# A change to a kernel

A Trainium2 kernel in raw Bass. Each change is traced through the code before it is run; then its result is given, and at the end why.

## The inputs

The reference program's inputs, by name, type and shape:

~~~text
x: float32 [8, 2048, 64]
adj: int32 [2048, 2048]
L0_gnn_W: float32 [64, 64]
L0_gnn_a: float32 [128, 2048]
L1_gnn_Wh: float32 [4, 64, 64]
L1_gnn_bh: float32 [4, 64]
L1_gnn_Wo: float32 [64, 256]
L1_gnn_bo: float32 [64]
L1_gnn_gamma: float32 [64]
L1_gnn_beta: float32 [64]
L2_gnn_weight: float32 [64, 64]
L2_gnn_a: float32 [128, 1]
L3_gnn_W: float32 [64, 64]
L3_gnn_a: float32 [128]
~~~

## The kernel

This version passes the check below. Parts that the changes do not touch are left out, as marked.

~~~python
import concourse.bass as bass
from concourse import mybir
from contextlib import ExitStack
F32 = mybir.dt.float32
F32R = mybir.dt.float32r
BF16 = mybir.dt.bfloat16
I32 = mybir.dt.int32
ALU = mybir.AluOpType
ACT = mybir.ActivationFunctionType
X_AXIS = mybir.AxisListType.X
B, N, D = 8, 2048, 64
P = 128
NB = N // P
H = 4
BANK = 512
NC = N // BANK
HALF = N // 2
# ... lines 18 to 21 left out
GAT2, ADD1, ADD2 = H, H + 1, H + 2
SLOPES = {ADD1: 0.01, ADD2: 0.2}
CH = NB // NC
AHEAD = 8
TAIL = 8
GAP = 8
END_GAP = 9
SLOTS = 4
RING = 4
PROJ = {GAT2: 0, 0: 1, 1: 0, 2: 1, 3: 0}
class Row:
    def __init__(self, unit, t, hn, k):
        self.unit, self.t, self.hn, self.k = unit, t, hn, k
        self.gat = unit <= GAT2
        self.odd, self.pair, self.place = k % 2 == 1, k // 2, k % NB
class Segment:
    def __init__(self, order, carried, ahead, tasks):
        self.first = AHEAD if carried else 0
        self.rows, self.tasks = [], {}
        self.blocks = sum(2 for pair in order if pair)
        k = n_gat = n_add = act_tiles = dve_tiles = 0
        if ahead:
            order = order + pairs_of(GAT2, 2)[:AHEAD // 2]
        for pair in order:
# ... lines 46 to 48 left out
            unit, hn, first = pair
# ... lines 50 to 61 left out
        blocks = [r for r in self.rows if r]
        for before, row in zip([None] + blocks, blocks):
            row.slot_user, row.before = row.k - RING, before
        own = [r for r in blocks if r.k < self.blocks]
# ... lines 66 to 71 left out
        for step, name, unit, c in tasks:
            self.tasks.setdefault(step, []).append((name, unit, c))
        assert all(k == "before" or int(k) in self.steps for k in self.tasks), self.tasks.keys()
# ... lines 75 to 79 left out
        row = self.row(step)
# ... lines 81 to 85 left out
    def row_of(self, unit, t):
        return [r for r in self.rows if r and r.unit == unit and r.t == t and r.k < self.blocks][0]
    def tally(self, *names):
        return sum(name in names for tasks in self.tasks.values() for name, _, _ in tasks)
def pairs_of(unit, hn):
    return [(unit, hn, t) for t in range(0, NB, 2)]
def at(order, unit, t):
    rows = [(pair[0], pair[2] + r) if pair else None for pair in order for r in range(2 if pair else 1)]
    return rows.index((unit, t))
# ... lines 95 to 109 stand in the diff
    return pairs_of(GAT2, 2) + heads[0:8] + pairs_of(ADD1, 0) + heads[8:32] + pairs_of(ADD2, 0)
def main_loop():
    order = loop_order()
# ... lines 113 to 138 stand in the diff
    tasks = []
    a1, a2 = NB + END_GAP, 2 * (NB + END_GAP)
    for c in range(NC):
        n = CH * c
        names = ("la", "lb", "lc", "ld", "xt", "h", "r")
        times = (10, 11, 12, 13, 14, 14.5, 15) if c < NC - 1 else (10, 10, 11, 11, 12, 12, 12)
        tasks += [(n + time, name, ADD1 if name in ("xt", "h", "r") else GAT2, c) for name, time in zip(names, times)]
        rb, xt, h = (11, 12, 12.5) if c < NC - 1 else (10, 11, 11)
        tasks += [(a1 + n + 10, "ra", ADD1, c), (a1 + n + rb, "rb", ADD1, c)]
        tasks += [(a1 + n + xt, "xt", ADD2, c), (a1 + n + h, "h", ADD2, c)]
        tasks += [(a1 + (17, 18, 21, 24)[c], "r", ADD2, c)]
        tasks += [(a2 + n + 10, "ra", ADD2, c), (a2 + n + 10, "rb", ADD2, c)]
    return Segment(order, True, False, tasks)
PROLOGUE, LOOP, EPILOGUE = prologue(), main_loop(), epilogue()
class Count:
    def __init__(self, sem, each):
        self.sem, self.each, self.n, self.batch = sem, each, 0, None
    def value(self, n=None):
        n = self.n if n is None else n
        return n if self.batch is None else self.batch * self.each + n
def enter_loop(counts, b):
    for c in counts:
        c.batch, c.start = b, c.n
def leave_loop(counts):
    for c in counts:
        assert c.n - c.start == c.each, (c.sem, c.n - c.start, c.each)
        c.batch, c.n = None, c.start + (B - 1) * c.each
# ... lines 166 to 174 left out
def stand_alone_wait(eng, sem, value, gates):
    eng.wait_ge(sem, value)
    eng.sem_inc(gates, 1)
def center(nc, dve, x, sums, groups):
    drain_link(dve)
    nc.vector.tensor_reduce(sums, x, axis=X_AXIS, op=ALU.add)
# ... lines 181 to 183 left out
def variance(nc, dve, x, sq, var, var_ready):
# ... lines 185 to 187 left out
    nc.vector.tensor_reduce(var, sq, axis=X_AXIS, op=ALU.add)
    drain_link(dve)
    nc.vector.tensor_scalar(var, var, 1.0 / D, EPS, ALU.mult, ALU.add).then_inc(var_ready, 1)
def spread(v, groups):
    return v.unsqueeze(2).to_broadcast([P, groups, D])
def gated_sum_layer(nc, x, xt, adj, w, at, x1, mask, ident, half_power, shut_by, out_sem):
    BD = B * D
# ... lines 195 to 197 left out
    ACCS = 5
    ctx = ExitStack()
    with ctx:
        def sb(name, shape, dt):
            return ctx.enter_context(nc.sbuf_tensor(name, shape, dt))
        def ps(name):
            return ctx.enter_context(nc.psum_tensor(name, [P, BANK], F32))
        def sem(name):
            return ctx.enter_context(nc.semaphore(name))
        xtp = sb("xtp", [P, PAIRS, N + 1], F32)
        w2 = sb("w2", [P, P], F32)
        hn = sb("hn", [P, NB, BD], F32)
# ... lines 210 to 226 left out
        xt_in = [sem(f"xt_in{c}") for c in range(NC)]
# ... lines 228 to 247 left out
        block = ctx.enter_context(nc.Block())
        xn = x.rearrange("b (k p) d -> p k b d", p=P)
        x1n = x1.rearrange("b (k p) d -> p k b d", p=P)
        @block.sync
        def _(sp):
            sp.wait_ge(cleared, 2)
            sp.dma_start(w2[0:D, 0:D], w).then_inc(w_in, 16)
            sp.dma_start(w2[D:P, D:P], w).then_inc(w_in, 16)
            for c in range(NC):
                for pair in range(PAIRS):
                    first, end = max(1, c * BANK), (c + 1) * BANK
                    sp.dma_start(xtp[:, pair, 1 + first:1 + end], xt[pair, :, first:end]).then_inc(xt_in[c], 16)
            for k in range(NB):
                for half in range(2):
                    if k >= 1:
                        sp.wait_ge(adj_used, 2 * k + half - 1)
# ... lines 264 to 266 left out
        def _(pool):
# ... lines 268 to 272 left out
            nc.gpsimd.memset(ident[:], 0.0).then_inc(id_ready, 1)
# ... lines 274 to 281 left out
        def _(pe):
            pe.wait_ge(w_in, 32)
            pe.wait_ge(id_ready, 5)
            for k in range(NB):
# ... lines 286 to 289 left out
                for pair in range(PAIRS):
                    last = nc.tensor.matmul(ph[:, pair * P:(pair + 1) * P],
                                            xtp[:, pair, 1 + k * P:1 + (k + 1) * P], w2[:],
                                            start=True, stop=True)
                last.then_inc(h_ready, 1)
                if k >= 1:
                    pe.wait_ge(rest_ready, k)
                for pair in range(PAIRS):
                    last = nc.tensor.matmul(pshift[:, pair * P:(pair + 1) * P],
                                            xtp[:, pair, k * P:(k + 1) * P], w2[:],
                                            start=True, stop=True)
                last.then_inc(hs_ready, 1)
                pe.wait_ge(hn_copied, k + 1)
                last = nc.tensor.matmul(psum[:], ones[:], hn[:, k, :], start=(k == 0), stop=(k == NB - 1))
            last.then_inc(sum_ready, 1)
            for j in range(NB):
                pe.wait_ge(adj_used, 2 * j + 2)
                pe.wait_ge(parts_ready, j + 1)
                for i in range(JOUTER):
                    for part in range(3):
                        last = nc.tensor.matmul(acc[i][:], mask[:, j, i * P:(i + 1) * P],
                                                parts[:, part, j, :], start=(j == 0 and part == 0),
                                                stop=(j == NB - 1 and part == 2))
                    if j == NB - 1:
                        last.then_inc(acc_ready, 1)
            for i in range(JOUTER, NB):
                if i >= ACCS:
                    pe.wait_ge(acc_read, i - ACCS + 1)
                for j in range(NB):
                    for part in range(3):
                        last = nc.tensor.matmul(acc[i % ACCS][:], mask[:, j, i * P:(i + 1) * P],
                                                parts[:, part, j, :], start=(j == 0 and part == 0),
                                                stop=(j == NB - 1 and part == 2))
                last.then_inc(acc_ready, 1)
        @block.scalar
        def _(act):
# ... lines 326 to 329 left out
            for k in range(2):
                act.dma_start(xb[:, k, :].rearrange("p (b d) -> p b d", b=B), xn[:, k]).then_inc(blk_in[k], 16)
                act.dma_start(ab[:, k, :], at[k * P:(k + 1) * P, :]).then_inc(blk_in[k], 16)
            for k in range(NB):
                act.wait_ge(h_ready, k + 1)
                nc.scalar.copy(hn[:, k, :], ph[:]).then_inc(hn_copied, 1)
                act.wait_ge(hs_ready, k + 1)
                nc.scalar.copy(parts[:, 0, k, :], pshift[:]).then_inc(part1, 1)
            act.wait_ge(sum_ready, 1)
            nc.scalar.copy(hsum[:], psum[:]).then_inc(sum_copied, 1)
            for k in range(NB):
# ... lines 341 to 347 left out
                act.dma_start(x1n[:, k, B], t1[:, k % 2, 0:D]).then_inc(stored[k % 2], 16)
                if k + 2 < NB:
# ... lines 350 to 352 left out
                    act.dma_start(ab[:, k % 2, :], at[(k + 2) * P:(k + 3) * P, :]).then_inc(blk_in[k % 2], 16)
# ... lines 354 to 356 left out
        def _(dve):
            for k in range(NB):
# ... lines 359 to 364 left out
                nc.vector.tensor_tensor(r, pshift[:], parts[:, 0, k, :], ALU.subtract).then_inc(rest_ready, 1)
# ... lines 366 to 371 left out
            def finish_block(i):
                t3 = t1[:, i % 2, :].rearrange("p (b d) -> p b d", b=B)
                dve.wait_ge(pow_done, i + 1)
                nc.vector.tensor_tensor(t3, t3, spread(st[:, 2, :], B), ALU.mult).then_inc(x1_ready, 1)
            for i in range(NB):
# ... lines 377 to 386 left out
                nc.vector.tensor_tensor(t2[:].rearrange("p (b d) -> p b d", b=B),
                                        acc[i % ACCS][:].rearrange("p (b d) -> p b d", b=B), a2,
                                        ALU.mult).then_inc(acc_read, 1)
# ... lines 390 to 419 left out
def attention_layers(nc, x1, out, whd, bh, wod, bo, gamma, beta, w2, a2, w3, a3,
                     mask, ident, half_power, shut_by):
    ctx = ExitStack()
    with ctx:
        def sb(name, shape, dt):
            return ctx.enter_context(nc.sbuf_tensor(name, shape, dt))
        def sem(name):
            return ctx.enter_context(nc.semaphore(name))
        xin = sb("xin", [P, 2, CH, D], F32)
        xb = sb("xb", [P, NB, D], F32)
        xz = sb("xz", [P, N], F32)
        xt = xz[0:D, :]
        zt = xz[:].rearrange("p (i k n) -> p i k n", i=2, k=2)
        xc = xz[D:P, 0:BANK]
        y = sb("y", [P, NB, D], F32)
        tmp = sb("tmp", [P, CH, D], F32)
        z = sb("z", [P, NB, H * D], F32)
        ha = [sb(f"ha{i}", [P, N], F32R) for i in range(2)]
        hb = [sb(f"hb{i}", [P, N], F32R) for i in range(2)]
        hn = [sb(f"hn{i}", [P, NB, D], F32) for i in range(3)]
        rows = sb("rows", [P, RING, N], F32)
        sr = sb("sr", [P, N], F32)
        pt = sb("pt", [P, NB, SLOTS, P], F32)
        ot = sb("ot", [P, P], F32)
        ob = sb("ob", [P, 2, D], F32)
        shut = sb("shut", [P, P], BF16)
# ... lines 446 to 456 stand in the diff
        bet = sb("bet", [P, D], F32)
        st = sb("st", [P, 3, NB], F32)
        ls = sb("ls", [P, 2, NB], F32)
        rt = sb("rt", [P, NB], F32)
        av = y[D:P, 0:4, :]
        wa = y[D:P, 4:5, :]
        pss = ctx.enter_context(nc.psum_tensor("pss", [P, N], F32))
        tp = [ctx.enter_context(nc.psum_tensor(f"tp{i}", [P, BANK], F32)) for i in range(2)]
        po = ctx.enter_context(nc.psum_tensor("po", [P, BANK], F32))
        px = ctx.enter_context(nc.psum_tensor("px", [P, BANK], F32))
        gates = sem("gates")
        const_in = sem("const_in")
        slopes_set = sem("slopes_set")
        xin_in = [sem(f"xin_in{c}") for c in range(2)]
        xb_in = sem("xb_in")
        x_done = sem("x_done")
        x_out = sem("x_out")
        x_ready = sem("x_ready")
        xn_psum = sem("xn_psum")
        xn_ready = sem("xn_ready")
        xt_psum = sem("xt_psum")
        xt_ready = sem("xt_ready")
        z_ready = sem("z_ready")
# ... lines 480 to 487 stand in the diff
        right_psum = sem("right_psum")
        sr_ready = sem("sr_ready")
        scores_ready = sem("scores_ready")
        lift_ready = sem("lift_ready")
        mr_ready = sem("mr_ready")
        scores_read = sem("scores_read")
        exp_ready = sem("exp_ready")
# ... lines 495 to 505 left out
        block = ctx.enter_context(nc.Block())
        CONSTS = 10
        ROWS = LOOP.blocks
        PAIRS = LOOP.pairs
        TASKS = LOOP.tally
        @block.sync
        def _(sp):
            for tile, src in (
                (wh, whd.rearrange("h c n -> c h n")),
                (wo[:], wod.rearrange("(k p) n -> p k n", p=P)),
                (wl[D:P, 0, 0:D], w2),
                (wl[D:P, 1, 0:D], w3),
                (av[:, 0:2, :], a2.rearrange("(o s d) -> o s d", o=1, s=2).to_broadcast([D, 2, D])),
                (av[:, 2:4, :], a3.rearrange("(o s d) -> o s d", o=1, s=2).to_broadcast([D, 2, D])),
                (bhs[:], bh.rearrange("(o h) d -> o h d", o=1).to_broadcast([P, H, D])),
                (bos[:], bo.rearrange("(o d) -> o d", o=1).to_broadcast([P, D])),
                (gam[:], gamma.rearrange("(o d) -> o d", o=1).to_broadcast([P, D])),
# ... lines 523 to 550 stand in the diff
                sp.wait_ge(x_done, (B - 1) * NC + c + 1)
                sp.dma_start(dst[:, blocks, :], xb[:, blocks, :]).then_inc(x_out, 16)
# ... lines 553 to 558 stand in the diff
            xb_c = Count(xb_in, 16)
            copied_c = Count(back_copied, PAIRS)
            rc_c = Count(rc_ready, PAIRS)
            sr_c = Count(sr_ready, TASKS("r"))
            tr_c = Count(tr_ready, ROWS * NC)
            mr_c = Count(mr_ready, LOOP.adds)
            counts = (norms, xb_c, copied_c, rc_c, sr_c, tr_c, mr_c)
            def wait(count, n=None):
                stand_alone_wait(pool, count.sem, count.value(n), gates)
            def run_task(name, unit, c):
                blocks = slice(c * CH, (c + 1) * CH)
                yc, xbc, rstd = y[:, blocks, :], xb[:, blocks, :], st[:, 2, blocks]
                if name in ("lb", "ld", "rb"):
                    norms.n += 1
                    wait(norms)
                    nc.gpsimd.tensor_tensor(rstd, st[:, 1, blocks], half_power[:, 0:CH], ALU.pow)
                    drain_link(pool)
                if name == "lb":
                    nc.gpsimd.tensor_tensor(yc, yc, spread(rstd, CH), ALU.mult)
                    drain_link(pool)
                    nc.gpsimd.tensor_tensor(yc, yc, each(gam), ALU.mult)
# ... lines 580 to 586 left out
                elif name in ("ld", "rb"):
                    nc.gpsimd.tensor_tensor(xbc, xbc, spread(rstd, CH), ALU.mult)\
                      .then_inc(x_done if unit == ADD2 else x_ready, 1)
# ... lines 590 to 593 left out
            def mask_row(row):
                if row.t == 0:
                    wait(sr_c)
# ... lines 597 to 600 left out
                wait(tr_c, tr_c.n + NC * (row.slot_user + 1))
                masked = nc.gpsimd.tensor_tensor(rows[:, row.slot, :], sr[:], mask[:, row.t, :], ALU.add)
                if row.unit == ADD2:
                    drain_link(pool)
                    own = rows[:, row.slot, row.t * P:(row.t + 1) * P]
                    masked = nc.gpsimd.tensor_tensor(own, own, shut[:], ALU.add)
                masked.then_inc(mr_ready, 1)
            def finish(row):
                p, unit, pair = row.pair, row.unit, slice(row.t - 1, row.t + 1)
# ... lines 610 to 614 left out
                if not row.gat:
                    nc.gpsimd.tensor_tensor(dst, ob[:], scales, ALU.mult).then_inc(out_done, 1)
# ... lines 617 to 619 left out
                bias = (bhs[:, unit, :] if unit < H else bos[:]).unsqueeze(1).to_broadcast([P, 2, D])
                nc.gpsimd.tensor_tensor(dst, dst, bias, ALU.add).then_inc(out_done, 1)
            def run_segment(segment):
# ... lines 623 to 633 left out
                rc_c.n += segment.pairs
                tr_c.n += NC * segment.blocks
                mr_c.n += segment.adds
            run_segments(pool, counts, run_segment)
        @block.tensor
        def _(pe):
            xin_c = [Count(xin_in[c], 32) for c in range(2)]
            xr_c = Count(x_ready, TASKS("xt"))
# ... lines 642 to 648 stand in the diff
            read_c = Count(scores_read, ROWS * 2)
            exp_c = Count(exp_ready, ROWS)
            copied = {"act": Count(pt_act, LOOP.act_tiles), "dve": Count(pt_dve, LOOP.dve_tiles)}
# ... lines 652 to 658 stand in the diff
                stand_alone_wait(pe, count.sem, count.value(n), gates)
            def wait_copy(row, q):
                count = copied[row.copier[q]]
                wait(count, count.n + row.count[q] + 1)
            def px_free():
                if px_copied[0] is not None:
                    wait(px_copied[0])
            def px_used(count):
                count.n += 1
                px_copied[0] = count
            def run_task(name, unit, c):
                cols = slice(c * BANK, (c + 1) * BANK)
                if name == "xn":
                    px_free()
                    xin_c[c % 2].n += 16
                    wait(xin_c[c % 2])
                    for q in range(CH):
                        last = nc.tensor.transpose(px[0:D, q * P:(q + 1) * P], xin[:, c % 2, q, :], ident[:])
                    last.then_inc(xn_psum, 1)
                    px_used(xn_c)
                elif name == "xt":
                    px_free()
                    xr_c.n += 1
                    wait(xr_c)
                    for q in range(CH):
                        last = nc.tensor.transpose(px[0:D, q * P:(q + 1) * P], xb[:, c * CH + q, :], ident[:])
                    last.then_inc(xt_psum, 1)
                    px_used(xt_c)
                elif name in ("z0", "z1"):
                    k = int(name[1])
                    px_free()
                    if k == 0:
                        z_c.n += 1 if c else (H - 1) * NC + 1
                        wait(z_c)
                    for q in range(CH):
                        last = nc.tensor.transpose(px[:, q * P:(q + 1) * P],
                                                   z[:, c * CH + q, k * P:(k + 1) * P], ident[:])
                    last.then_inc(zt_psum, 1)
# ... lines 697 to 717 stand in the diff
                    px_free()
                    wait(xt_c)
                    for q in range(CH):
# ... lines 721 to 728 stand in the diff
                    for q in range(CH):
                        k = c * CH + q
                        last = nc.tensor.transpose(px[:, q * P:(q + 1) * P],
                                                   rt[:, k:k + 1].to_broadcast([P, P]), ident[:])
                    last.then_inc(right_psum, 1)
                    px_used(sr_c)
# ... lines 735 to 741 stand in the diff
                    for c in range(half * NC // 2, (half + 1) * NC // 2):
                        cols = slice(c * BANK, (c + 1) * BANK)
                        moving = ha[i][:, cols]
                        nc.tensor.matmul(pss[:, cols], ha[i][:, rows_t], moving, start=True, stop=False)
                        last = nc.tensor.matmul(pss[:, cols], hb[i][:, rows_t], moving, start=False, stop=True)
                    last.then_inc(scores_ready, 1)
            def turn(row, q):
                if q >= 2:
                    wait_copy(row, q - 2)
                elif row.before:
                    wait_copy(row.before, q + 2)
                for r in range(CH):
                    jb = CH * q + r
                    last = nc.tensor.transpose(tp[q % 2][:, r * P:(r + 1) * P],
                                               rows[:, row.slot, jb * P:(jb + 1) * P], ident[:])
                last.then_inc(tr_ready, 1)
            def turn_back(row):
                wait(ot_c, ot_c.n + row.pair + 1)
                px_free()
                nc.tensor.transpose(px[:, 0:P], ot[:], ident[:]).then_inc(back_ready, 1)
                px_used(back_c)
            def sum_values(row, half):
                first = (row.k - 1) % SLOTS
                for q in (2 * half, 2 * half + 1):
                    wait_copy(row, q)
                if half == 0 and (row.pair or ot_c.n):
                    wait(ot_c, ot_c.n + row.pair)
                for r in range(half * NB // 2, (half + 1) * NB // 2):
                    for side in range(2):
                        last = nc.tensor.matmul(
                            po[side * D:(side + 1) * D, 0:P], hn[row.hn][:, r, :], pt[:, r, first + side, :],
                            start=(r == 0), stop=(r == NB - 1))
                if half == 1:
                    last.then_inc(pv_ready, 1)
            def run_segment(segment):
                for task in segment.tasks.get("before", ()):
                    run_task(*task)
                for s in segment.steps:
# ... lines 780 to 784 left out
                    if row and row.t == 0:
                        wait(hn_c)
                    if turned:
                        wait(exp_c, exp_c.n + turned.k + 1)
# ... lines 789 to 801 left out
                exp_c.n += segment.blocks
                ot_c.n += segment.pairs
                read_c.n += 2 * segment.blocks
                copied["act"].n += segment.act_tiles
                copied["dve"].n += segment.dve_tiles
            pe.wait_ge(const_in, 16 * CONSTS)
            pe.wait_ge(slopes_set, 1)
            run_segments(pe, counts, run_segment)
        @block.scalar
        def _(act):
            xn_c = Count(xn_psum, TASKS("xn"))
# ... lines 813 to 818 stand in the diff
            lr_c = Count(lr_ready, TASKS("h"))
            read_c = Count(scores_read, ROWS * 2)
            tr_c = Count(tr_ready, ROWS * NC)
# ... lines 822 to 828 stand in the diff
                count.n += 1
                wait(count)
            def run_task(name, unit, c):
                cols = slice(c * BANK, (c + 1) * BANK)
                blocks = slice(c * CH, (c + 1) * CH)
                if name == "xn":
                    next_of(xn_c)
                    nc.scalar.copy(xt[:, cols], px[0:D, :]).then_inc(xn_ready, 1)
                elif name == "xt":
                    next_of(xt_c)
                    nc.scalar.copy(xc, px[0:D, :]).then_inc(xt_ready, 1)
                elif name in ("z0", "z1"):
# ... lines 841 to 861 stand in the diff
                    nc.scalar.mul(sr[:, cols], px[:], SLOPES[unit]).then_inc(sr_ready, 1)
            where = [None]
            def hn_of(unit):
                return [r.hn for r in where[0].rows if r and r.unit == unit][0]
            def copy_tile(row, q):
                if not row or row.copier[q] != "act":
                    return
                if row.pair >= 2 or pv_c.n:
                    wait(pv_c, pv_c.n + row.pair - 1)
                wait(tr_c, tr_c.n + NC * row.k + q + 1)
                nc.scalar.copy(pt[:, CH * q:CH * (q + 1), row.k % SLOTS, :],
                               tp[q % 2][:].rearrange("p (j n) -> p j n", n=P)).then_inc(pt_act, 1)
            def take_sums(row):
                if row.pair or back_c.n:
                    wait(back_c, back_c.n + row.pair)
                wait(pv_c, pv_c.n + row.pair + 1)
                nc.scalar.copy(ot[:], po[:, 0:P]).then_inc(ot_ready, 1)
            def take_back(row):
                if row.pair or out_c.n:
                    wait(out_c, out_c.n + row.pair)
                wait(back_c, back_c.n + row.pair + 1)
                nc.scalar.copy(ob[:].rearrange("p r n -> p (r n)"),
                               px[:, 0:P]).then_inc(back_copied, 1)
            def lift_row(row, half):
                slope = SLOPES[row.unit]
                cols = slice(half * HALF, (half + 1) * HALF)
                if row.t == 0 and half == 0:
                    wait(lr_c)
                    wait(sr_c)
                wait(read_c, read_c.n + 2 * (row.k - 1) + half + 1)
                nc.scalar.activation(pss[:, cols], sr[:, cols], ACT.Relu, scale=(1.0 - slope) / slope,
                                     bias=ls[:, row.unit - ADD1, row.t:row.t + 1]).then_inc(lift_ready, 1)
            def run_segment(segment):
# ... lines 895 to 897 left out
                for s in segment.steps:
# ... lines 899 to 907 left out
                    if row:
                        wait(read_c, read_c.n + 2 * row.k + 2)
# ... lines 910 to 917 left out
                    copy_tile(turned, 3)
                    if segment.odd(s - 4):
                        take_sums(segment.odd(s - 4))
                read_c.n += 2 * segment.blocks
                tr_c.n += NC * segment.blocks
                pv_c.n += segment.pairs
                back_c.n += segment.pairs
                out_c.n += segment.pairs
# ... lines 926 to 933 stand in the diff
            mr_c = Count(mr_ready, LOOP.adds)
            tr_c = Count(tr_ready, ROWS * NC)
# ... lines 936 to 942 stand in the diff
            def next_of(count):
                count.n += 1
                wait(count)
            def run_task(name, unit, c):
                cols = slice(c * BANK, (c + 1) * BANK)
                blocks = slice(c * CH, (c + 1) * CH)
# ... lines 949 to 969 stand in the diff
                    nc.vector.scalar_tensor_tensor(out=yc, in0=yc, scalar=0.2, in1=yc, op0=ALU.mult,
                                                   op1=ALU.max)
                    center(nc, dve, yc, sums, CH)
                elif name == "lb":
                    variance(nc, dve, yc, sq, var, var_ready)
                elif name == "lc":
                    next_of(mid_c)
                    center(nc, dve, xbc, sums, CH)
                elif name in ("ld", "rb"):
                    variance(nc, dve, xbc, sq, var, var_ready)
                elif name == "ra":
                    wait(out_c, out_c.n + where[0].row_of(unit, CH * (c + 1) - 1).pair + 1)
# ... lines 982 to 984 left out
            def masked_scores(row, half):
                cols = slice(half * HALF, (half + 1) * HALF)
                scores = rows[:, row.slot, cols]
                if half == 0:
                    if not row.gat:
                        wait(mr_c, mr_c.n + row.nth + 1)
                    elif row.slot_user >= 0 or tr_c.n:
                        wait(tr_c, tr_c.n + NC * (row.slot_user + 1))
                else:
                    drain_link(dve)
                count = scores_c if row.gat else lift_c
                wait(count, count.n + 2 * row.nth + half + 1)
# ... lines 997 to 1000 left out
            def copy_tile(row, q):
                if not row or row.copier[q] != "dve":
                    return
                if row.pair >= 2 or pv_c.n:
                    wait(pv_c, pv_c.n + row.pair - 1)
                wait(tr_c, tr_c.n + NC * row.k + q + 1)
                nc.vector.tensor_copy(pt[:, CH * q:CH * (q + 1), row.k % SLOTS, :],
                                      tp[q % 2][:].rearrange("p (j n) -> p j n", n=P)).then_inc(pt_dve, 1)
            def bend_block(row):
                part = z[:, row.t + 1 - CH:row.t + 1, row.unit * D:(row.unit + 1) * D]
                wait(out_c, out_c.n + row.pair + 1)
                nc.vector.scalar_tensor_tensor(out=part, in0=part, scalar=0.2, in1=part, op0=ALU.mult,
                                               op1=ALU.max).then_inc(z_ready, 1)
            def invert_sums(row):
                pair = slice(row.place - 1, row.place + 1)
                wait(exp_c, exp_c.n + row.k + 1)
                nc.vector.reciprocal(rc[:, pair], rs[:, pair]).then_inc(rc_ready, 1)
# ... lines 1018 to 1045 left out
            for k in range(2):
                for side in range(2):
# ... lines 1048 to 1051 left out
                    last = nc.vector.tensor_reduce(wl[D:P, k, D + side:D + side + 1], wa, axis=X_AXIS, op=ALU.add)
            last.then_inc(slopes_set, 1)
            run_segments(dve, counts, run_segment)
def build(nc, x, xt, adj, w0, a0, whd, bh, wod, bo, gamma, beta, w2, a2, w3, a3, out):
    x1 = nc.dram_tensor("x1", [B + 1, N, D], F32).ap()
    with ExitStack() as ctx:
        mask = ctx.enter_context(nc.sbuf_tensor("mask", [P, NB, N], BF16))
        shut_by = ctx.enter_context(nc.sbuf_tensor("shut_by", [P, NB], F32))
        ident = ctx.enter_context(nc.sbuf_tensor("ident", [P, P], F32))
        half_power = ctx.enter_context(nc.sbuf_tensor("half_power", [P, NB], F32))
        gated_sum_layer(nc, x, xt, adj, w0, a0, x1, mask, ident, half_power, shut_by, None)
        attention_layers(nc, x1, out, whd, bh, wod, bo, gamma, beta, w2, a2, w3, a3,
                         mask, ident, half_power, shut_by)
def kernel(x, adj, L0_gnn_W, L0_gnn_a, L1_gnn_Wh, L1_gnn_bh, L1_gnn_Wo, L1_gnn_bo, L1_gnn_gamma,
           L1_gnn_beta, L2_gnn_weight, L2_gnn_a, L3_gnn_W, L3_gnn_a):
    import numpy as np
    import concourse.bacc as bacc
    from concourse.bass_utils import run_bass_kernel_spmd as run
    def c(v):
        return np.ascontiguousarray(v)
    x = np.asarray(x)
    wh = np.asarray(L1_gnn_Wh).transpose(0, 2, 1)
    wo = np.asarray(L1_gnn_Wo).T
    arrays = {
        "x": c(x),
        "xt": c(x.transpose(0, 2, 1).reshape(B // 2, 2 * D, N)),
# ... lines 1078 to 1086 stand in the diff
        "w2": c(L2_gnn_weight),
        "a2": c(np.asarray(L2_gnn_a).reshape(-1)),
        "w3": c(L3_gnn_W),
        "a3": c(L3_gnn_a),
    }
    nc = bacc.Bacc("TRN2", target_bir_lowering=False, num_devices=1, dynamic_dma_scratch_size=1024)
    args = [nc.dram_tensor(f"in_{n}", a.shape, mybir.dt.from_np(a.dtype), kind="ExternalInput").ap()
            for n, a in arrays.items()]
    out = nc.dram_tensor("out_0", [B, N, D], F32, kind="ExternalOutput").ap()
# ... lines 1096 to 1098 left out
~~~

## The check

Each version is built for the chip and then run in the instruction-level simulator with its race detector on. The run must end, and the outputs must be finite and agree with the reference within bounds. A version can fail by a data race, a semaphore race, a deadlock, NaN or inf, wrong values, a read of memory that it has not written, or a refusal by the build. The simulator fills memory that was never written with NaN and refuses most reads of bytes that still belong to an earlier tile. The race detector takes semaphore waits and drains, with what follows from them, as order. Queue order serves between TensorE's matmuls and transposes, except in the row-tile case below; on another engine it does not order a compute instruction's write after an earlier compute instruction's read, whatever the distance. It also counts as data races, when nothing orders them, two engines on one PSUM bank and 32-partition quadrant, reads included; two matmuls from different row tiles of one tiling mode into one bank and quadrant; and two Pool instructions in which different Q7 cores both read or both write the same 16 partitions, the cores being counted from each operand's start partition. A wait on an engine's compute instruction covers its earlier compute instructions. Most reads of SBUF or PSUM bytes last written under another tensor's name are refused, padding included.

## Change 1, to the kernel above

~~~diff
--- before.py
+++ after.py
@@ -95,15 +95,15 @@
 def prologue():
     order = [pair for u, hn in ((0, 1), (1, 2), (2, 1), (3, 2)) for pair in pairs_of(u, hn)] + [None] * GAP
     tasks = [("before", "xn", 0, c) for c in range(NC)]
-    tasks += [("before", name, 0, c) for c in range(NC) for name in ("proj", "hn")]
+    tasks += [("before", name, 0, g) for g in range(2) for name in ("proj", "hn")]
     for u in range(H - 1):
-        for c in range(NC):
-            tasks += [(NB * u + 3 + 3 * c, "proj", u + 1, c), (NB * u + 4 + 3 * c, "hn", u + 1, c)]
+        for g in range(2):
+            tasks += [(NB * u + 4 + 5 * g, "proj", u + 1, g), (NB * u + 5 + 5 * g, "hn", u + 1, g)]
     end = NB * H
-    tasks += [(end - 4, "z0", GAT2, 0), (end - 3, "z1", GAT2, 0), (end - 1, "z0", GAT2, 1), (end - 0.5, "z1", GAT2, 1)]
-    tasks += [(end, "proj", GAT2, 0), (end + 3, "z0", GAT2, 2), (end + 3.5, "z1", GAT2, 2), (end + 4, "hn", GAT2, 0)]
-    tasks += [(end + n, name, GAT2, c) for c, n in ((1, 5), (2, 6)) for name in ("proj", "hn")]
-    tasks += [(end + GAP - 1, name, GAT2, 3) for name in ("z0", "z1", "proj", "hn")]
+    tasks += [(end - 4, "z0", GAT2, 0), (end - 3, "z1", GAT2, 0), (end - 1, "z0", GAT2, 1), (end, "z1", GAT2, 1)]
+    tasks += [(end + 1, "proj", GAT2, 0), (end + 3, "z0", GAT2, 2), (end + 4, "z1", GAT2, 2), (end + 5, "hn", GAT2, 0)]
+    tasks += [(end + GAP - 1, name, GAT2, 3) for name in ("z0", "z1")]
+    tasks += [(end + GAP - 1, name, GAT2, 1) for name in ("proj", "hn")]
     return Segment(order, False, True, tasks)
 def loop_order():
     heads = [pair for u, hn in ((0, 1), (1, 2), (2, 1), (3, 2)) for pair in pairs_of(u, hn)]
@@ -113,26 +113,22 @@
     tasks = []
     for c in range(NC):
         n = CH * c
-        xn, proj, hn = ((8, 9, 9.5), (10, 10.5, 11), (11.5, 12, 13), (13.5, 14, 15))[c]
-        tasks += [(xn, "xn", 0, c), (proj, "proj", 0, c), (hn, "hn", 0, c)]
+        tasks += [((8, 9, 10, 11.5)[c], "xn", 0, c)]
         tasks += [(10 + n, "la", GAT2, c), (11 + n, "lb", GAT2, c), (13 + n, "lc", GAT2, c), (14 + n, "ld", GAT2, c)]
         tasks += [(15.5 + n, "xt", ADD1, c), (16 + n, "h", ADD1, c), (17 + n, "r", ADD1, c)]
-        tasks += [(36 + 2 * c, "proj", 1, c), (37 + 2 * c, "hn", 1, c)]
-        tasks += [(50 + 3 * c, "proj", 2, c), (51 + 3 * c, "hn", 2, c)]
-        tasks += [(68 + 3 * c, "proj", 3, c), (69 + 3 * c, "hn", 3, c)]
         for unit in (ADD1, ADD2):
             end = at(order, unit, n + CH - 1)
             tasks += [(end + 7, "ra", unit, c), (end + 8, "rb", unit, c)]
-        tasks += [(80 + 2 * c, "xt", ADD2, c), (81 + 2 * c, "h", ADD2, c), (81.5 + 2 * c, "r", ADD2, c)]
-    end = [at(order, H - 1, CH * c + CH - 1) for c in range(NC)]
-    last = end[NC - 1]
-    tasks += [(end[0] + 8, "z0", GAT2, 0), (end[0] + 8.5, "z1", GAT2, 0)]
-    tasks += [(end[1] + 8, "z0", GAT2, 1), (end[1] + 8.5, "z1", GAT2, 1), (last + 1, "proj", GAT2, 0)]
-    tasks += [(last + 4, "z0", GAT2, 2), (last + 4.5, "z1", GAT2, 2), (last + 5, "hn", GAT2, 0)]
-    tasks += [(last + 6, "proj", GAT2, 1), (last + 6.5, "hn", GAT2, 1)]
-    tasks += [(last + 8, "proj", GAT2, 2), (last + 8.5, "hn", GAT2, 2)]
-    tasks += [(last + 10, "z0", GAT2, 3), (last + 10.5, "z1", GAT2, 3)]
-    tasks += [(last + 12, "proj", GAT2, 3), (last + 12.5, "hn", GAT2, 3)]
+        xt = (53, 59, 71, 81)[c]
+        tasks += [(xt, "xt", ADD2, c), (xt + 1, "h", ADD2, c), (xt + 2, "r", ADD2, c)]
+    for unit, times in ((0, (9.5, 11, 12, 13)), (1, (22, 23, 26, 27)), (2, (51, 52, 57, 58)), (3, (69, 70, 75, 76))):
+        for g in range(2):
+            tasks += [(times[2 * g], "proj", unit, g), (times[2 * g + 1], "hn", unit, g)]
+    last = at(order, H - 1, NB - 1)
+    tasks += [(last - 4, "z0", GAT2, 0), (last - 3, "z1", GAT2, 0), (last, "z0", GAT2, 1), (last + 1, "z1", GAT2, 1)]
+    tasks += [(last + 2, "proj", GAT2, 0), (last + 4, "z0", GAT2, 2), (last + 5, "hn", GAT2, 0)]
+    tasks += [(last + 6, "z1", GAT2, 2), (last + 8, "z0", GAT2, 3), (last + 9, "z1", GAT2, 3)]
+    tasks += [(last + 10, "proj", GAT2, 1), (last + 11, "hn", GAT2, 1)]
     return Segment(order, True, True, tasks)
 def epilogue():
     order = pairs_of(GAT2, 2) + [None] * END_GAP + pairs_of(ADD1, 0) + [None] * END_GAP + pairs_of(ADD2, 1)
@@ -446,11 +442,11 @@
         nm = sb("nm", [P, NB, 2], F32)
         rs = sb("rs", [P, NB], F32)
         rc = sb("rc", [P, NB], F32)
-        whf = sb("whf", [P, H * 2 * D], F32)
-        wh = whf[0:D, :].rearrange("p (h n) -> p h n", h=H)
-        hf = whf[D:P, :]
-        wo = sb("wo", [P, 2, 2 * D], F32)
-        wl = sb("wl", [P, 2, D + 2], F32)
+        wts = sb("wts", [P, H * D], F32)
+        wh = wts[0:D, :].rearrange("p (h n) -> p h n", h=H)
+        wl = wts[:, 0:2 * (D + 2)].rearrange("p (k n) -> p k n", k=2)
+        wo = sb("wo", [P, 2, D], F32)
+        hc = sb("hc", [P, BANK], F32)
         bhs = sb("bhs", [P, H, D], F32)
         bos = sb("bos", [P, D], F32)
         gam = sb("gam", [P, D], F32)
@@ -480,8 +476,10 @@
         zt_psum = sem("zt_psum")
         zt_ready = sem("zt_ready")
         proj_psum = sem("proj_psum")
-        h1_ready = sem("h1_ready")
-        h2_ready = sem("h2_ready")
+        hc_ready = sem("hc_ready")
+        high_ready = sem("high_ready")
+        low_ready = sem("low_ready")
+        halves_in = sem("halves_in")
         hn_psum = sem("hn_psum")
         hn_ready = sem("hn_ready")
         lr_ready = sem("lr_ready")
@@ -523,28 +521,55 @@
                 (bet[:], beta.rearrange("(o d) -> o d", o=1).to_broadcast([P, D])),
             ):
                 sp.dma_start(tile, src).then_inc(const_in, 16)
+            low_c = Count(low_ready, TASKS("proj"))
+            read_c = Count(xn_psum, NC)
+            done_c = Count(x_done, NC)
+            sent_c = Count(x_out, 16 * NC)
+            counts = (low_c, read_c, done_c, sent_c)
+            def wait(count):
+                stand_alone_wait(sp, count.sem, count.value(), gates)
+            def mirror_halves(unit, g):
+                ha_u, hb_u = ha[PROJ[unit]], hb[PROJ[unit]]
+                low_c.n += 1
+                wait(low_c)
+                for chunk, own, other in ((2 * g, slice(0, D), slice(D, P)), (2 * g + 1, slice(D, P), slice(0, D))):
+                    cols = slice(chunk * BANK, (chunk + 1) * BANK)
+                    sp.dma_start(hb_u[other, cols].bitcast(F32), ha_u[own, cols].bitcast(F32)).then_inc(halves_in, 16)
+                    sp.dma_start(ha_u[other, cols].bitcast(F32), hb_u[own, cols].bitcast(F32)).then_inc(halves_in, 16)
+            def load_chunk(src, c):
+                read_c.n += 1
+                wait(read_c)
+                sp.dma_start(xin[:, c % 2], src[:, c % NC * CH:(c % NC + 1) * CH, :]).then_inc(xin_in[c % 2], 16)
             src = x1[0].rearrange("(k p) d -> p k d", p=P)
             for c in range(2):
                 sp.dma_start(xin[:, c], src[:, c * CH:(c + 1) * CH, :]).then_inc(xin_in[c], 16)
             sp.dma_start(xb[:], src).then_inc(xb_in, 16)
             for c in range(2, NC + 2):
-                src = x1[c // NC].rearrange("(k p) d -> p k d", p=P)
-                sp.wait_ge(xn_psum, c - 1)
-                sp.dma_start(xin[:, c % 2], src[:, c % NC * CH:(c % NC + 1) * CH, :]).then_inc(xin_in[c % 2], 16)
+                load_chunk(x1[c // NC].rearrange("(k p) d -> p k d", p=P), c)
+            for unit in range(H + 1):
+                for g in range(2):
+                    mirror_halves(unit, g)
             with sp.Fori(0, B - 1) as b:
+                enter_loop(counts, b)
                 for c in range(2, NC + 2):
-                    src = x1[bass.ds(b + 1 + c // NC, 1)].rearrange("o (k p) d -> p (o k) d", p=P)
-                    stand_alone_wait(sp, xn_psum, b * NC + NC + c - 1, gates)
-                    sp.dma_start(xin[:, c % 2], src[:, c % NC * CH:(c % NC + 1) * CH, :])\
-                      .then_inc(xin_in[c % 2], 16)
+                    load_chunk(x1[bass.ds(b + 1 + c // NC, 1)].rearrange("o (k p) d -> p (o k) d", p=P), c)
+                    if c == 3:
+                        mirror_halves(0, 0)
+                mirror_halves(0, 1)
+                for unit in range(1, H + 1):
+                    for g in range(2):
+                        mirror_halves(unit, g)
                 dst = out[bass.ds(b, 1)].rearrange("o (k p) d -> p (o k) d", p=P)
                 for c in range(NC):
                     blocks = slice(c * CH, (c + 1) * CH)
-                    stand_alone_wait(sp, x_done, b * NC + c + 1, gates)
+                    done_c.n += 1
+                    wait(done_c)
                     sp.dma_start(dst[:, blocks, :], xb[:, blocks, :]).then_inc(x_out, 16)
-                stand_alone_wait(sp, x_out, b * (16 * NC) + 16 * NC, gates)
+                sent_c.n += 16 * NC
+                wait(sent_c)
                 sp.dma_start(xb[:], x1[bass.ds(b + 1, 1)].rearrange("o (k p) d -> p (o k) d", p=P))\
                   .then_inc(xb_in, 16)
+                leave_loop(counts)
             dst = out[B - 1].rearrange("(k p) d -> p k d", p=P)
             for c in range(NC):
                 blocks = slice(c * CH, (c + 1) * CH)
@@ -553,6 +578,7 @@
             sp.wait_ge(x_out, B * 16 * NC)
             for c in range(2):
                 sp.wait_ge(xin_in[c], 16 * (2 * B + 1))
+            sp.wait_ge(halves_in, 128 * (H + 1) * B)
         @block.gpsimd
         def _(pool):
             norms = Count(var_ready, TASKS("lb", "ld", "rb"))
@@ -642,7 +668,8 @@
             xn_c = Count(xn_ready, TASKS("xn"))
             xt_c = Count(xt_ready, TASKS("xt"))
             zt_c = Count(zt_ready, TASKS("z0", "z1"))
-            h2_c = Count(h2_ready, TASKS("proj"))
+            hc_c = Count(hc_ready, TASKS("proj"))
+            halves_c = Count(halves_in, 64 * TASKS("proj"))
             hn_c = Count(hn_ready, TASKS("hn", "h"))
             lr_c = Count(lr_ready, TASKS("h"))
             sr_c = Count(sr_ready, TASKS("r"))
@@ -652,7 +679,7 @@
             back_c = Count(back_copied, PAIRS)
             ot_c = Count(ot_ready, PAIRS)
             z_c = Count(z_ready, H * NC)
-            counts = (*xin_c, xr_c, xn_c, xt_c, z_c, zt_c, h2_c, hn_c, lr_c, sr_c, read_c, exp_c, copied["act"],
+            counts = (*xin_c, xr_c, xn_c, xt_c, z_c, zt_c, hc_c, halves_c, hn_c, lr_c, sr_c, read_c, exp_c, copied["act"],
                       copied["dve"], back_c, ot_c)
             px_copied = [None]
             def wait(count, n=None):
@@ -697,21 +724,27 @@
                     px_used(zt_c)
                 elif name == "proj":
                     px_free()
-                    if unit == GAT2:
-                        wait(zt_c)
-                        for k in range(2):
-                            last = nc.tensor.matmul(px[:], wo[:, k, :], zt[:, c % 2, k, :],
-                                                    start=(k == 0), stop=(k == 1))
-                    else:
-                        wait(xn_c)
-                        last = nc.tensor.matmul(px[:], wh[:, unit, :], xt[:, cols], start=True, stop=True)
+                    wait(zt_c if unit == GAT2 else xn_c)
+                    for q in range(CH):
+                        own = slice(q * P, (q + 1) * P)
+                        for k in range(2 if unit == GAT2 else 1):
+                            for side in range(2):
+                                if unit == GAT2:
+                                    weights, moving = wo[:, k, :], zt[:, side, k, own]
+                                else:
+                                    first = (2 * c + side) * BANK + q * P
+                                    weights, moving = wh[:, unit, :], xt[:, first:first + P]
+                                last = nc.tensor.matmul(px[side * D:(side + 1) * D, own], weights, moving,
+                                                        start=(k == 0), stop=(k == 1 or unit != GAT2))
                     last.then_inc(proj_psum, 1)
-                    px_used(h2_c)
+                    px_used(hc_c)
+                    halves_c.n += 64
                 elif name == "hn":
                     px_free()
-                    for q in range(CH):
-                        last = nc.tensor.transpose(px[:, q * D:(q + 1) * D], hf[:, q * P:(q + 1) * P],
-                                                   ident[D:P, D:P])
+                    wait(hc_c)
+                    for q in range(2 * CH):
+                        side, block = slice(q // CH * D, (q // CH + 1) * D), slice(q % CH * P, (q % CH + 1) * P)
+                        last = nc.tensor.transpose(px[:, q * D:(q + 1) * D], hc[side, block], ident[side, side])
                     last.then_inc(hn_psum, 1)
                     px_used(hn_c)
                 elif name == "h":
@@ -721,8 +754,8 @@
                         last = nc.tensor.matmul(px[:, q * (D + 2):(q + 1) * (D + 2)], xc[:, q * P:(q + 1) * P],
                                                 wl[D:P, unit - ADD1, :], start=True, stop=True)
                     last.then_inc(hn_psum, 1)
-                    px_used(lr_c)
-                    hn_c.n += 1
+                    lr_c.n += 1
+                    px_used(hn_c)
                 elif name == "r":
                     px_free()
                     wait(lr_c)
@@ -735,7 +768,7 @@
             def dot_products(row):
                 i, rows_t = PROJ[row.unit], slice(row.t * P, (row.t + 1) * P)
                 if row.t == 0:
-                    wait(h2_c)
+                    wait(halves_c)
                 for half in range(2):
                     if row.k:
                         wait(read_c, read_c.n + 2 * (row.k - 1) + half + 1)
@@ -813,6 +846,8 @@
             xt_c = Count(xt_psum, TASKS("xt"))
             zt_c = Count(zt_psum, TASKS("z0", "z1"))
             proj_c = Count(proj_psum, TASKS("proj"))
+            hc_c = Count(hc_ready, TASKS("proj"))
+            low_c = Count(low_ready, TASKS("proj"))
             hn_c = Count(hn_psum, TASKS("hn", "h"))
             right_c = Count(right_psum, TASKS("r"))
             sr_c = Count(sr_ready, TASKS("r"))
@@ -822,7 +857,7 @@
             pv_c = Count(pv_ready, PAIRS)
             back_c = Count(back_ready, PAIRS)
             out_c = Count(out_done, PAIRS)
-            counts = (xn_c, xt_c, zt_c, proj_c, hn_c, right_c, sr_c, lr_c, read_c, tr_c, pv_c, back_c, out_c)
+            counts = (xn_c, xt_c, zt_c, proj_c, hc_c, low_c, hn_c, right_c, sr_c, lr_c, read_c, tr_c, pv_c, back_c, out_c)
             def wait(count, n=None):
                 stand_alone_wait(act, count.sem, count.value(n), gates)
             def next_of(count):
@@ -841,21 +876,27 @@
                     next_of(zt_c)
                     nc.scalar.copy(zt[:, c % 2, int(name[1]), :], px[:]).then_inc(zt_ready, 1)
                 elif name == "proj":
-                    i = PROJ[unit]
+                    i, top, bottom = PROJ[unit], slice(2 * c * BANK, (2 * c + 1) * BANK), \
+                        slice((2 * c + 1) * BANK, (2 * c + 2) * BANK)
+                    if low_c.n or low_c.batch is not None:
+                        wait(low_c)
+                    low_c.n += 1
                     next_of(proj_c)
-                    nc.scalar.copy(ha[i][0:D, cols], px[0:D, :])
-                    nc.scalar.copy(hb[i][D:P, cols], px[D:P, :])
-                    nc.scalar.copy(hf, px[D:P, :]).then_inc(h1_ready, 1)
+                    nc.scalar.copy(hc[:], px[:]).then_inc(hc_ready, 1)
+                    next_of(hc_c)
+                    nc.scalar.copy(ha[i][0:D, top], hc[0:D, :])
+                    nc.scalar.copy(hb[i][D:P, bottom], hc[D:P, :]).then_inc(high_ready, 1)
                 elif name == "hn":
                     next_of(hn_c)
-                    nc.scalar.copy(hn[hn_of(unit)][:, blocks, :],
-                                   px[:, 0:CH * D].rearrange("p (k d) -> p k d", d=D)).then_inc(hn_ready, 1)
+                    nc.scalar.copy(hn[hn_of(unit)][:, 2 * CH * c:2 * CH * (c + 1), :],
+                                   px[:].rearrange("p (k d) -> p k d", d=D)).then_inc(hn_ready, 1)
                 elif name == "h":
                     next_of(hn_c)
                     lr_c.n += 1
-                    nc.scalar.copy(hn[hn_of(unit)][:, blocks, :],
-                                   px[:, 0:CH * (D + 2)].rearrange("p (k d) -> p k d", d=D + 2)[:, :, 0:D])\
-                      .then_inc(hn_ready, 1)
+                    pair = px[:, 0:CH * (D + 2)].rearrange("p (k d) -> p k d", d=D + 2)
+                    nc.scalar.mul(ls[:, unit - ADD1, blocks].unsqueeze(2), pair[:, :, D:D + 1], 1.0 - SLOPES[unit])
+                    nc.scalar.copy(rt[:, blocks].unsqueeze(2), pair[:, :, D + 1:D + 2]).then_inc(lr_ready, 1)
+                    nc.scalar.copy(hn[hn_of(unit)][:, blocks, :], pair[:, :, 0:D]).then_inc(hn_ready, 1)
                 elif name == "r":
                     next_of(right_c)
                     sr_c.n += 1
@@ -926,8 +967,7 @@
             run_segments(act, counts, run_segment)
         @block.vector
         def _(dve):
-            h1_c = Count(h1_ready, TASKS("proj"))
-            hn_c = Count(hn_ready, TASKS("hn", "h"))
+            high_c = Count(high_ready, TASKS("proj"))
             mid_c = Count(mid_ready, TASKS("lb"))
             scores_c = Count(scores_ready, LOOP.gats * 2)
             lift_c = Count(lift_ready, LOOP.adds * 2)
@@ -936,7 +976,7 @@
             pv_c = Count(pv_ready, PAIRS)
             out_c = Count(out_done, PAIRS)
             exp_c = Count(exp_ready, ROWS)
-            counts = (exp_c, h1_c, hn_c, mid_c, scores_c, lift_c, mr_c, tr_c, pv_c, out_c)
+            counts = (exp_c, high_c, mid_c, scores_c, lift_c, mr_c, tr_c, pv_c, out_c)
             where = [None]
             def wait(count, n=None):
                 stand_alone_wait(dve, count.sem, count.value(n), gates)
@@ -949,21 +989,12 @@
                 yc, xbc, sq = y[:, blocks, :], xb[:, blocks, :], tmp[:]
                 sums, var = (st[:, n, blocks] for n in range(2))
                 if name == "proj":
-                    i = PROJ[unit]
-                    next_of(h1_c)
-                    nc.vector.tensor_tensor(ha[i][D:P, cols], px[D:P, :], hb[i][D:P, cols].bitcast(F32),
-                                            ALU.subtract)
-                    nc.vector.tensor_tensor(hb[i][0:D, cols], px[0:D, :], ha[i][0:D, cols].bitcast(F32),
-                                            ALU.subtract).then_inc(h2_ready, 1)
-                elif name == "hn":
-                    hn_c.n += 1
-                elif name == "h":
-                    next_of(hn_c)
-                    pair = px[:, 0:CH * (D + 2)].rearrange("p (k d) -> p k d", d=D + 2)
-                    nc.vector.tensor_scalar(ls[:, unit - ADD1, blocks].unsqueeze(2), pair[:, :, D:D + 1],
-                                            1.0 - SLOPES[unit], None, ALU.mult)
-                    nc.vector.tensor_copy(rt[:, blocks].unsqueeze(2), pair[:, :, D + 1:D + 2])\
-                      .then_inc(lr_ready, 1)
+                    i, top, bottom = PROJ[unit], slice(2 * c * BANK, (2 * c + 1) * BANK), \
+                        slice((2 * c + 1) * BANK, (2 * c + 2) * BANK)
+                    next_of(high_c)
+                    nc.vector.tensor_tensor(hb[i][0:D, top], hc[0:D, :], ha[i][0:D, top].bitcast(F32), ALU.subtract)
+                    nc.vector.tensor_tensor(ha[i][D:P, bottom], hc[D:P, :], hb[i][D:P, bottom].bitcast(F32),
+                                            ALU.subtract).then_inc(low_ready, 1)
                 elif name == "la":
                     wait(out_c, out_c.n + where[0].row_of(GAT2, CH * (c + 1) - 1).pair + 1)
                     drain_link(dve)
@@ -1078,9 +1109,9 @@
         "adj": c(adj),
         "w0": c(L0_gnn_W),
         "a0": c(np.asarray(L0_gnn_a).T),
-        "whd": c(np.concatenate([wh, wh], axis=2)),
+        "whd": c(wh),
         "bh": c(L1_gnn_bh),
-        "wod": c(np.concatenate([wo, wo], axis=1)),
+        "wod": c(wo),
         "bo": c(L1_gnn_bo),
         "gamma": c(L1_gnn_gamma),
         "beta": c(L1_gnn_beta),
~~~

### Trace

1. Hunks in order.
- `prologue`, `main_loop`: "proj"/"hn" become two groups per unit; times move; ADD2 "xt" goes to 53, 59, 71, 81.
- SBUF: `wts` holds `wh` (partitions 0:64) and `wl` (used at 64:128); `wo` is halved; new `hc` [128, 512].
- Semaphores: `h1_ready`, `h2_ready` are replaced by `hc_ready`, `high_ready`, `low_ready`, `halves_in`.
- SP: new `mirror_halves`, four SBUF-to-SBUF DMAs into `ha`/`hb` per call; waits rewritten with Counts; final wait on `halves_in`.
- PE: "proj" writes both partition halves of `px`; "hn" makes eight transposes from `hc`; "h" frees `px` on `hn_c`; `dot_products` waits `halves_c`.
- ACT: "proj" copies `px` to `hc`, then the high parts; "h" takes over the `ls` and `rt` writes.
- DVE: "proj" subtracts from `hc`; its "hn" and "h" go, with `next_of(hn_c)`.
- Host: weights no longer duplicated.

2. Space and aliases. `wts` is 1024 B against `whf` 2048 B; `wo` saves 512 B; `wl` saves 528 B; `hc` adds 2048 B. The net is −16 B. `wl[D:P, k, 0:66]` covers columns 0:132 of partitions 64:128 and `wh` partitions 0:64: disjoint, one tensor name.

3. Counts per loop trip. TASKS("proj") = 4·2 + 2 = 10. SP calls `mirror_halves` (0,0), (0,1), then 4·2 = 10 times; `leave_loop` holds. `halves_c.each` = 640 = 10·64. The final wait is 128·5·8 = 5120 = 640·8, matching. "hn" plus "h" is 10 + 8 on both PE and ACT. `load_chunk`: prologue waits 1..4, formerly c−1 = 1..4; loop waits 4b + 5..8, formerly 4b + 4 + c − 1. `done_c` 4b + c + 1 and `sent_c` 64b + 64 agree with the old values.

4. PE "proj" into `px`. For unit < 4: K = 64 on partitions 0:64, outputs at partitions 0:64 and 64:128, one row tile, two column tiles; legal. For GAT2: per q, k = 0 has `start=True` on each side (different quadrants), then k = 1 adds. The next q's start clears bits only after q's group ended. Group g reads `zt[:, side]`, chunks 2g and 2g+1. In the loop, "z0" chunk 2 at last+4 overwrites `zt[:, 0]` after proj g=0 at last+2; ACT waits `zt_psum`, which follows those matmuls on PE. Ordered.

5. PE "hn". The lines: `side, block = slice(q // CH * D, ...)` and `transpose(px[:, q * D:(q + 1) * D], hc[side, block], ident[side, side])`. CH = 4, D = 64.
- q = 0..3: `hc[0:64, ...]`, `ident[0:64, 0:64]`, output `px[0:128, 0:256]`.
- q = 4..7: `hc[64:128, ...]`, `ident[64:128, 64:128]`, output `px[0:128, 256:512]`.
`px` is [128, 512] fp32, one bank, and every output spans all four quadrants. The Trainium skill, "TensorE: Matmul & The Clock Gate", takes the row tile from the operands' start partition and treats a transpose as a matmul. So q = 3 runs in row tile 0 and q = 4 in row tile 64, both with 64 rows and 128 output partitions: one tiling mode. Does anything order them? The only waits, `px_free()` and `wait(hc_c)`, stand before the loop; the only increment is `last.then_inc(hn_psum, 1)` after q = 7. The Trainium skill, "PSUM — Partial Sum Buffer", says different row tiles cannot use one bank at the same time and software must synchronise them; disjoint columns do not help. The check withholds queue order across row tiles. The old code used partitions 64:128 for all four transposes, so this is new. It is a PSUM bank conflict, in the prologue's "before" task ("hn", 0, 0).

6. What runs before step 5's conflict? The "before" order is xn×4, proj(0,0), hn(0,0). PE proj waits `xn_c` = 4. ACT skips `wait(low_c)` (n = 0), waits `proj_psum` ≥ 1, copies all of `px` (columns 0:512 and both halves written in step 4) and increments `hc_ready`. PE waits `hc_ready` ≥ 1 and issues the eight transposes. Nothing there depends on `halves_in`. Meanwhile SP may issue its first four mirror DMAs; no wait on `halves_in` occurs until `dot_products` of row t = 0, which comes after all "before" tasks on PE.

7. Mirror DMA operands. Source and destination are both `.bitcast(F32)`, so no cast is asked of the SP queue. `ha`/`hb` are F32R and are later read by matmuls; the Trainium skill, "DMA: Bandwidth & Descriptors", says a float32r destination always casts, which the bitcast sidesteps. Whether the build accepts F32-typed writes feeding an F32R matmul the Trainium skill does not say; the printed lines show no refusal. Chunk 2g: `hb[64:128]` ← `ha[0:64]` (high), `ha[64:128]` ← `hb[0:64]` (low). Chunk 2g+1: `hb[0:64]` ← `ha[64:128]` (low), `ha[0:64]` ← `hb[64:128]` (high). This equals the old layout. Sources are covered by `wait(low_c)`: DVE's increment follows `next_of(high_c)`.

8. `halves_in` waits. Unit 0 row t = 0 waits 128. Could later DMAs fill that count? The next mirror needs `low_ready` ≥ 3, which needs PE's proj at step 4, after that wait on PE. Each later unit follows the same pattern: loop unit 0 waits after both projs, before step 22. In the loop GAT2's proj g=1 stands at last+10; last = 16+16+16+48−1 = 95 by `loop_order` (GAT2 16 rows, heads[0:8] 16, ADD1 16, heads[8:32] 48), so step 105, before the look-ahead rows at 112. The target always equals all DMAs issued so far.

9. Reuse of `hc`. ACT's copy waits `low_c` for DVE's previous reads; PE's "hn" reads precede the next proj's `proj_psum` increment. ACT's own earlier reads of `hc` are covered through `high_ready` → DVE → `low_ready`. Closed by `wait(low_c)`.

10. SP order in the loop. The `x_done` stores come after mirror(GAT2, 1), whose proj is at step 105. ADD2 rows are 96..111 and its "rb" comes later, so `x_done` does not precede it. `load_chunk` c = 4 waits the third "xn" (step 10), after mirror(0,0) from step 9.5; c = 5 waits step 11.5; mirror(0,1) follows step 12. No cycle appears.

11. ACT "h" and the moved ADD2 tasks. `px` is now read by ACT alone and freed by its last copy (`hn_ready`). `rt` is rewritten after PE's "r" through the next `hn_psum`. ADD2 "r" at step 55 overwrites `sr` after ADD1 rows 32..47. ADD2 "xt" c = 3 at 81 follows "rb" at 47 + 8. Unit 1's proj at 22 rewrites `ha[0]` after GAT2 rows 0..15, ordered through `proj_psum`.

12. Weighing. Step 5 is certain on every schedule and is met in the first "hn" task of the attention prologue, before any wait on `halves_in`. The build question of step 7 would come earlier but is not shown by the printed lines. The forecast is a data race: transposes from row tiles 0 and 64 writing the one bank `px` with no wait between q = 3 and q = 4.

Verdict before the run: it fails with a data race (chance of passing: 7 in 100).

### Result

The version failed with a data race.

~~~text
PsumBankConflict: PSUM bank conflict (core 0): PE WRITE(px) and the earlier PE WRITE(px) both use PSUM bank 7, partitions 0-31, and nothing orders them: the earlier instruction is PE instruction #940 and engine PE is only synchronized with PE instructions through #936. PSUM collision: two Tensor Engine matmuls from different row tiles (stationary operands at SBUF partitions 0 and 64, tiling mode 64x128) write the same PSUM bank quadrant (partitions 0-127 and 0-127) without ordering. The PE array runs different row tiles of one tiling mode concurrently; on trn2 this is NRT error 1004 (PSUM_COLLISION) at 4 or more fp32 columns per matmul and silently wrong sums at 1-2 columns.
Prior Instruction I-3933 :  PE Matmult out=[dt.float32@px_set+192:[[512, 128], [1, 64]]] in=[dt.float32@ident_set:[[128, 64], [1, 64]], dt.float32@hc_set+384:[[512, 64], [1, 128]]] start_tensor_calc=True stop_tensor_calc=True is_transpose=True tile_size=(64, 128) tile_position=(0, 0) 
Current Instruction I-3934 :  PE Matmult out=[dt.float32@px_set+256:[[512, 128], [1, 64]]] in=[dt.float32@ident_set+8256:[[128, 64], [1, 64]], dt.float32@hc_set+32768:[[512, 64], [1, 128]]] start_tensor_calc=True stop_tensor_calc=True is_transpose=True tile_size=(64, 128) tile_position=(64, 0) 
~~~

## Trying a fix

Step 5 found it: instructions I-3933 and I-3934 are q = 3 (hc columns 384:512 to px columns 192:256, tile position (0, 0)) and q = 4 (hc partition 64 to px columns 256:320, tile position (64, 0)). Transposing both halves of hc together leaves one row tile.

~~~diff
--- before.py
+++ after.py
@@ -743,7 +743,7 @@
                     px_free()
                     wait(hc_c)
-                    for q in range(2 * CH):
-                        side, block = slice(q // CH * D, (q // CH + 1) * D), slice(q % CH * P, (q % CH + 1) * P)
-                        last = nc.tensor.transpose(px[:, q * D:(q + 1) * D], hc[side, block], ident[side, side])
+                    for q in range(CH):
+                        block = slice(q * P, (q + 1) * P)
+                        last = nc.tensor.transpose(px[:, block], hc[:, block], ident[:])
                     last.then_inc(hn_psum, 1)
                     px_used(hn_c)
@@ -889,6 +889,10 @@
                 elif name == "hn":
                     next_of(hn_c)
-                    nc.scalar.copy(hn[hn_of(unit)][:, 2 * CH * c:2 * CH * (c + 1), :],
-                                   px[:].rearrange("p (k d) -> p k d", d=D)).then_inc(hn_ready, 1)
+                    turned = px[:].rearrange("p (q n) -> p q n", n=P)
+                    for side in range(2):
+                        first = (2 * c + side) * CH
+                        last = nc.scalar.copy(hn[hn_of(unit)][:, first:first + CH, :],
+                                              turned[:, :, side * D:(side + 1) * D])
+                    last.then_inc(hn_ready, 1)
                 elif name == "h":
                     next_of(hn_c)
~~~

Four transposes of 128 rows use the whole array, so no two row tiles share px. Block q of the upper half lands in columns q * 128 onward and its lower-half partner 64 columns later; two ScalarE copies restore the order of hn. Each task still increments hn_psum and hn_ready once, and no memory is added. The remaining risk is a fault further on in the mirrored halves, the shifted task times or the left-out guards, which the first stop hid. Chance of passing: 77 in 100.

The patched version passed the check.

The run confirms that four transposes over all 128 partitions of `hc`, with two ScalarE copies restoring the block order, pass the whole check, so none of the later faults that the forecast feared appeared; the patched version was not run on a chip. The patch cures the fault: the "hn" task no longer has two row tiles. It adds no wait and gives up no part of the change, at the price of one more copy per "hn" task.

## Why change 1 failed

Two matmuls or transposes from different row tiles of one tiling mode may not write one PSUM bank and quadrant unsynchronised; the message and the Trainium skill, "PSUM — Partial Sum Buffer", both say so. Before the change, all four "hn" transposes read partitions 64:128, one row tile, where queue order is enough. A chip would be harmed too: that page reports error 1004 from 4 fp32 columns per matmul, and these write 64 (not run on a chip).

The trace in hindsight. Step 5 decided it. That the conflict falls in the first "hn" task of the prologue is likely; the message does not name the task. Step 7 left the build question open; the result settles it, since the build accepted the `.bitcast(F32)` mirror DMAs. Steps 8 and 10 assumed a mapping of steps to rows whose lines are left out, and step 11 did not trace what guards the reuse of `sr`. The patched version keeps all of these and passes the check.

To carry over. When a change makes matmuls or PE transposes with no wait between them, consecutive or not, take operands from different row tiles of one tiling mode, check whether their outputs share a PSUM bank and quadrant. If they do, queue order and disjoint columns do not protect them.
